# Filler matmuls on TensorE in the idle stretches of a three-sublayer decoder block

A Trainium2 kernel in raw Bass, reviewed for correctness before it was run.

## The reference

~~~python
import numpy as np
import jax
import jax.numpy as jnp
def _softmax(x, axis=-1):
    return jax.nn.softmax(x, axis=axis)
def _gelu(x):
    return jax.nn.gelu(x, approximate=True)
def _silu(x):
    return jax.nn.silu(x)
def _sigmoid(x):
    return jax.nn.sigmoid(x)
def _layernorm(x, axis=-1, eps=1e-05):
    m = jnp.mean(x, axis=axis, keepdims=True)
    v = jnp.var(x, axis=axis, keepdims=True)
    return (x - m) / jnp.sqrt(v + eps)
def _scatter_add(tgt, idx, src, axis=0):
    return tgt.at[idx].add(src)
def _segment_sum(src, seg, n):
    return jax.ops.segment_sum(src, seg, n)
kernel_name = 'mk_decoder_postln_d1_seqx_r4_52bafe'
def setup_inputs(seed: int=0):
    np.random.seed(seed)
    _w = jnp.asarray
    def _rec_inputs():
        import jax
        import jax.numpy as jnp
        _rk = jax.random.key(seed)
        x = -0.0002928 + 1 * jax.random.normal(jax.random.fold_in(_rk, 1), (2, 1024, 256), jnp.float32)
        _lenS = 1024 - jax.random.randint(jax.random.fold_in(_rk, 7), (2,), 0, max(1, 1024 // 4) + 1, jnp.int32)
        _lenS2 = 64 - jax.random.randint(jax.random.fold_in(_rk, 8), (2,), 0, max(1, 64 // 4) + 1, jnp.int32)
        _ctx_1024P = jax.random.normal(jax.random.fold_in(_rk, 11), (2, 16, 256), jnp.float32)
        _ctx_1024c = jax.random.dirichlet(jax.random.fold_in(_rk, 511), 0.3 * jnp.ones((16,), jnp.float32), (2, 64))
        _ctx_1024t = jnp.einsum('bsk,bkd->bsd', _ctx_1024c, _ctx_1024P)
        _ctx_1024t = _ctx_1024t * jax.lax.rsqrt(jnp.mean(jnp.square(_ctx_1024t)) + 1e-12) * 0.953939
        ctx_1024 = 4.13588e-05 + 0.999923 * (_ctx_1024t + 0.3 * jax.random.normal(jax.random.fold_in(_rk, 611), (2, 64, 256), jnp.float32))
        return (x, ctx_1024)
    x, ctx_1024 = _rec_inputs()
    def _L0_attn_setup():
        import jax, jax.numpy as jnp
        import numpy as np
        B, T, D_MODEL, D_STATE = (8, 512, 256, 64)
        key = jax.random.key(seed)
        ks = jax.random.split(key, 10)
        def lecun(k, shape):
            fan_in = shape[0]
            return jax.random.normal(k, shape, dtype=jnp.float32) / jnp.sqrt(jnp.float32(fan_in))
        return {'x': jax.random.normal(ks[0], (B, T, D_MODEL), dtype=jnp.float32), 'W_in': lecun(ks[1], (D_MODEL, D_STATE)), 'b_in': jnp.zeros((D_STATE,), dtype=jnp.float32), 'W_gate': lecun(ks[2], (D_MODEL, D_MODEL)), 'b_gate': jnp.zeros((D_MODEL,), dtype=jnp.float32), 'W_out': lecun(ks[3], (D_MODEL, D_MODEL)), 'b_out': jnp.zeros((D_MODEL,), dtype=jnp.float32), 'A': lecun(ks[4], (D_STATE, D_STATE)) * 0.1, 'Bm': lecun(ks[5], (D_STATE, D_STATE)), 'C': lecun(ks[6], (D_MODEL, D_STATE)), 'D': lecun(ks[7], (D_MODEL, D_STATE))}
    _L0_attn_all = _L0_attn_setup()
    _L0_attn_in = {k: v for k, v in _L0_attn_all.items() if k in ('W_in', 'b_in', 'W_gate', 'b_gate', 'W_out', 'b_out', 'A', 'Bm', 'C', 'D')}
    del _L0_attn_all
    def _L0_xattn_setup():
        import jax, jax.numpy as jnp
        import numpy as np
        import math
        EMBED_DIM = 256
        NUM_HEADS = 16
        D_K = EMBED_DIM // NUM_HEADS
        B, S_DEC, S_ENC = (4, 256, 512)
        key = jax.random.key(seed)
        ks = jax.random.split(key, 12)
        s = 1.0 / math.sqrt(EMBED_DIM)
        return {'Q_decoder': jax.random.normal(ks[0], (B, S_DEC, EMBED_DIM), jnp.float32), 'K_encoder': jax.random.normal(ks[1], (B, S_ENC, EMBED_DIM), jnp.float32), 'V_encoder': jax.random.normal(ks[2], (B, S_ENC, EMBED_DIM), jnp.float32), 'Wq': jax.random.normal(ks[3], (EMBED_DIM, EMBED_DIM), jnp.float32) * s, 'bq': jnp.zeros((EMBED_DIM,), jnp.float32), 'Wk': jax.random.normal(ks[4], (EMBED_DIM, EMBED_DIM), jnp.float32) * s, 'bk': jnp.zeros((EMBED_DIM,), jnp.float32), 'Wv': jax.random.normal(ks[5], (EMBED_DIM, EMBED_DIM), jnp.float32) * s, 'bv': jnp.zeros((EMBED_DIM,), jnp.float32), 'Wo': jax.random.normal(ks[6], (EMBED_DIM, EMBED_DIM), jnp.float32) * s, 'bo': jnp.zeros((EMBED_DIM,), jnp.float32)}
    _L0_xattn_all = _L0_xattn_setup()
    _L0_xattn_in = {k: v for k, v in _L0_xattn_all.items() if k in ('Wq', 'bq', 'Wk', 'bk', 'Wv', 'bv', 'Wo', 'bo')}
    del _L0_xattn_all
    def _L0_ffn_setup():
        import jax, jax.numpy as jnp
        import numpy as np
        B, S, H = (4, 512, 256)
        E = 8
        GS = 2
        NG = E // GS
        F = int(H * 4 * (2.0 / 3.0))
        key = jax.random.key(seed)
        ks = jax.random.split(key, 7)
        sc_h = 1.0 / np.sqrt(H)
        sc_f = 1.0 / np.sqrt(F)
        return {'x': jax.random.normal(ks[0], (B, S, H), dtype=jnp.float32), 'Wr': jax.random.normal(ks[1], (H, E), dtype=jnp.float32) * sc_h, 'br': jnp.zeros((E,), dtype=jnp.float32), 'W_up': jax.random.normal(ks[2], (NG, H, F), dtype=jnp.float32) * sc_h, 'b_up': jax.random.normal(ks[3], (NG, F), dtype=jnp.float32) * 0.01, 'W_down': jax.random.normal(ks[4], (E, F, H), dtype=jnp.float32) * sc_f, 'b_down': jax.random.normal(ks[5], (E, H), dtype=jnp.float32) * 0.01}
    _L0_ffn_all = _L0_ffn_setup()
    _L0_ffn_in = {k: v for k, v in _L0_ffn_all.items() if k in ('Wr', 'br', 'W_up', 'b_up', 'W_down', 'b_down')}
    del _L0_ffn_all
    return {'x': x, 'ctx_1024': ctx_1024, 'L0_attn_W_in': _L0_attn_in['W_in'], 'L0_attn_b_in': _L0_attn_in['b_in'], 'L0_attn_W_gate': _L0_attn_in['W_gate'], 'L0_attn_b_gate': _L0_attn_in['b_gate'], 'L0_attn_W_out': _L0_attn_in['W_out'], 'L0_attn_b_out': _L0_attn_in['b_out'], 'L0_attn_A': _L0_attn_in['A'], 'L0_attn_Bm': _L0_attn_in['Bm'], 'L0_attn_C': _L0_attn_in['C'], 'L0_attn_D': _L0_attn_in['D'], 'L0_xattn_Wq': _L0_xattn_in['Wq'], 'L0_xattn_bq': _L0_xattn_in['bq'], 'L0_xattn_Wk': _L0_xattn_in['Wk'], 'L0_xattn_bk': _L0_xattn_in['bk'], 'L0_xattn_Wv': _L0_xattn_in['Wv'], 'L0_xattn_bv': _L0_xattn_in['bv'], 'L0_xattn_Wo': _L0_xattn_in['Wo'], 'L0_xattn_bo': _L0_xattn_in['bo'], 'L0_ffn_Wr': _L0_ffn_in['Wr'], 'L0_ffn_br': _L0_ffn_in['br'], 'L0_ffn_W_up': _L0_ffn_in['W_up'], 'L0_ffn_b_up': _L0_ffn_in['b_up'], 'L0_ffn_W_down': _L0_ffn_in['W_down'], 'L0_ffn_b_down': _L0_ffn_in['b_down']}
def reference(x, ctx_1024, L0_attn_W_in, L0_attn_b_in, L0_attn_W_gate, L0_attn_b_gate, L0_attn_W_out, L0_attn_b_out, L0_attn_A, L0_attn_Bm, L0_attn_C, L0_attn_D, L0_xattn_Wq, L0_xattn_bq, L0_xattn_Wk, L0_xattn_bk, L0_xattn_Wv, L0_xattn_bv, L0_xattn_Wo, L0_xattn_bo, L0_ffn_Wr, L0_ffn_br, L0_ffn_W_up, L0_ffn_b_up, L0_ffn_W_down, L0_ffn_b_down):
    import jax
    import jax.numpy as jnp
    def _L0_attn_ref(x, W_in, b_in, W_gate, b_gate, W_out, b_out, A, Bm, C, D):
        import jax, jax.numpy as jnp
        import numpy as np
        B, T, D_MODEL, D_STATE = (8, 512, 256, 64)
        u = x @ W_in + b_in
        gate = jax.nn.sigmoid(x @ W_gate + b_gate)
        u_t_first = jnp.swapaxes(u, 0, 1)
        h0 = jnp.zeros((x.shape[0], A.shape[0]), dtype=x.dtype)
        def step(h, u_t):
            h = h @ A + u_t @ Bm
            return (h, h)
        _, hs = jax.lax.scan(step, h0, u_t_first)
        hs = jnp.swapaxes(hs, 0, 1)
        y = jnp.einsum('btn,dn->btd', hs, C) + jnp.einsum('btn,dn->btd', u, D)
        y = y * gate
        return y @ W_out + b_out
    def _L0_xattn_ref(Q_decoder, K_encoder, V_encoder, Wq, bq, Wk, bk, Wv, bv, Wo, bo):
        import jax, jax.numpy as jnp
        import numpy as np
        import math
        EMBED_DIM = 256
        NUM_HEADS = 16
        D_K = EMBED_DIM // NUM_HEADS
        B, S_DEC, S_ENC = (4, 256, 512)
        b, sd, d = Q_decoder.shape
        se = K_encoder.shape[1]
        Q = (Q_decoder @ Wq + bq).reshape(b, sd, NUM_HEADS, D_K).transpose(0, 2, 1, 3)
        K = (K_encoder @ Wk + bk).reshape(b, se, NUM_HEADS, D_K).transpose(0, 2, 1, 3)
        V = (V_encoder @ Wv + bv).reshape(b, se, NUM_HEADS, D_K).transpose(0, 2, 1, 3)
        scores = jnp.einsum('bhqd,bhkd->bhqk', Q, K) / math.sqrt(D_K)
        attn = jax.nn.softmax(scores, axis=-1)
        out = jnp.einsum('bhqk,bhkd->bhqd', attn, V)
        out = out.transpose(0, 2, 1, 3).reshape(b, sd, d)
        return out @ Wo + bo
    def _L0_ffn_ref(x, Wr, br, W_up, b_up, W_down, b_down):
        import jax, jax.numpy as jnp
        import numpy as np
        B, S, H = (4, 512, 256)
        E = 8
        GS = 2
        NG = E // GS
        F = int(H * 4 * (2.0 / 3.0))
        b, s, h = x.shape
        n_tok = b * s
        k = n_tok // E
        xf = x.reshape(n_tok, h)
        logits = xf @ Wr + br
        Sm = jax.nn.softmax(logits, axis=-1)
        G_t, idx_t = jax.lax.top_k(Sm.T, k)
        G = G_t.T
        idx = idx_t.T
        tokens = xf[idx]
        group = jnp.arange(E) // GS
        Wu = W_up[group]
        bu = b_up[group]
        mid = jax.nn.silu(jnp.einsum('keh,ehf->kef', tokens, Wu) + bu)
        out = jnp.einsum('kef,efh->keh', mid, W_down) + b_down
        y = jnp.zeros_like(xf).at[idx].add(G[..., None] * out)
        return y.reshape(b, s, h)
    x = _layernorm(x + _L0_attn_ref(x, L0_attn_W_in, L0_attn_b_in, L0_attn_W_gate, L0_attn_b_gate, L0_attn_W_out, L0_attn_b_out, L0_attn_A, L0_attn_Bm, L0_attn_C, L0_attn_D), axis=-1)
    x = _layernorm(x + _L0_xattn_ref(x, ctx_1024, ctx_1024, L0_xattn_Wq, L0_xattn_bq, L0_xattn_Wk, L0_xattn_bk, L0_xattn_Wv, L0_xattn_bv, L0_xattn_Wo, L0_xattn_bo), axis=-1)
    x = _layernorm(x + _L0_ffn_ref(x, L0_ffn_Wr, L0_ffn_br, L0_ffn_W_up, L0_ffn_b_up, L0_ffn_W_down, L0_ffn_b_down), axis=-1)
    return x
_drawn_inputs = setup_inputs
def setup_inputs(seed=0):
    import zlib
    import numpy as np
    out = dict(_drawn_inputs(seed))
    spreads = {'L0_attn_b_in': (0.0, 0.1),
     'L0_attn_b_gate': (0.0, 0.378),
     'L0_attn_b_out': (0.0, 0.1),
     'L0_xattn_bq': (0.0, 0.1),
     'L0_xattn_bk': (0.0, 2.0),
     'L0_xattn_bv': (0.0, 0.1),
     'L0_xattn_bo': (0.0, 0.1),
     'L0_ffn_br': (0.0, 0.1)}
    factors = {'L0_ffn_b_up': 25.417, 'L0_ffn_b_down': 8.0}
    for name, (base, spread) in spreads.items():
        noise = np.random.default_rng([zlib.crc32(name.encode()), seed]).standard_normal(out[name].shape)
        drawn = base * np.exp(spread * noise) if base else spread * noise
        out[name] = jnp.asarray(drawn.astype(out[name].dtype))
    for name, factor in factors.items():
        out[name] = (out[name] * factor).astype(out[name].dtype)
    return out
~~~

## The kernel before

This version passed the check below.

Parts that the change does not touch are left out, as marked.

~~~python
from contextlib import ExitStack
import concourse.bass as bass
from concourse import mybir
def decoder_block(
    nc, x, ctx, w_in, b_in, w_gate, b_gate, w_out, b_out, a_mat, b_mat, c_mat, d_mat,
    wq, bq, wk, bk, wv, bv, wo, bo, wr, br, w_up, b_up, w_down, b_down, out,
):
    F32, F32R, BF16 = mybir.dt.float32, mybir.dt.float32r, mybir.dt.bfloat16
    I32, U32 = mybir.dt.int32, mybir.dt.uint32
    ALU, ACT, AX = mybir.AluOpType, mybir.ActivationFunctionType, mybir.AxisListType
    B, T, D = x.shape
    P = 128
    KC = D // P
    TOK = B * T
    L = 8
    CH = T // L
    NT = TOK // P
    NB = 4
    BLK = TOK // NB
    TPB = BLK // P
    NS = w_in.shape[1]
    SE = ctx.shape[1]
    DK = 16
    HD = D // DK
    PR = HD // 2
    E = wr.shape[1]
    TOP = TOK // E
    NG = w_up.shape[0]
    GS = E // NG
    F = w_up.shape[2]
    FC = -(-F // P)
    FW = [min(P, F - f * P) for f in range(FC)]
    RW = D + E
    EPS = 1e-5
    SCALE = DK ** -0.5
    ROUNDS = 15
    KQ = 3 * 32
    LAG = {"z1": -5, "mx": 2, "nmt": 6, "sc": 7, "pv": 11, "att": 12, "z2": 13, "x2t": 15, "lg": 16}
    LOW_BY_DVE = 5
    BY_POOL = 8
    UNITS = range(LAG["z1"], NT + LAG["lg"])
    LEVELS = [1 << k for k in range(7)]
    es = ExitStack()
    with es:
        def dram(name, shape):
            return nc.dram_tensor(name, shape, F32, kind="Internal").ap()
# ... lines 47 to 109 left out
        X = place("X", [P, NT, RW], F32)
# ... lines 111 to 113 left out
        XH = place("XH", [P, NB, KC, BLK], F32R)
        XL = place("XL", [P, NB, KC, BLK], F32R)
        YH = place("YH", [P, NB, KC, BLK], F32R, offset_of["XH"])
        YL = place("YL", [P, NB, KC, BLK], F32R, offset_of["XL"])
        QH = place("QH", [P, 2, KC, BLK], F32R, offset_of["XH"])
        QL = place("QL", [P, 2, KC, BLK], F32R, offset_of["XL"])
        HU = place("HU", [P, TOK], F32)
        NMT = place("NMT", [P, 2, BLK], F32R, offset_of["HU"])
        X2T = place("X2T", [P, 2, D], F32, end_of["NMT"])
        HUH = place("HUH", [P, TOK], F32R)
        HUL = place("HUL", [P, TOK], F32R)
        PT1 = place("PT1", [P, PR, BLK], F32, offset_of["HUH"])
        G = place("G", [P, NB, KC, BLK], F32)
        X1H = [place(f"X1H{r}", [P, KC, BLK], F32R, offset_of["G"] + 8192 * r) for r in range(2)]
        X1L = [place(f"X1L{r}", [P, KC, BLK], F32R, offset_of["G"] + 8192 * r + 4096) for r in range(2)]
        QS = place("QS", [P, 2, PR, BLK], F32R)
        PT0 = place("PT0", [P, PR, BLK], F32)
        PT = [PT0, PT1]
        WIN = [place(n, [P, KC, P], F32R) for n in ("WINH", "WINL")]
        WG = [place(n, [P, KC, D], F32R) for n in ("WGH", "WGL")]
        WOUT = [place(n, [P, KC, D], F32R) for n in ("WOUTH", "WOUTL")]
        WQ = [place(n, [P, KC, D], F32R) for n in ("WQH", "WQL")]
        WO = [place(n, [P, KC, D], F32R) for n in ("WOH", "WOL")]
        W1 = [place(n, [P, D], F32R) for n in ("W1H", "W1L")]
        KS = place("KS", [P, PR, B, P], F32R)
        KM = place("KM", [P, B, KC, HD // KC, SE], F32R)
        VB = place("VB", [P, B, PR, 2, DK + 1], F32)
        ATT = place("ATT", [P, TPB, D], F32)
        ATH = place("ATH", [P, 2, KC, P], F32R)
        ATL = place("ATL", [P, 2, KC, P], F32R)
        PW = place("PW", [NS, L + 1, NS], F32, offset_of["ATT"])
        PB = place("PB", [NS, 6, NS], F32, end_of["PW"])
        TW = place("TW", [NS, 9, NS], F32)
        HS = place("HS", [NS, B, CH + 1], F32)
        NMF = place("NMF", [P, TPB, HD], F32)
        NMS = place("NMS", [P, 2, TPB, PR, 2, 2], F32R)
        REC = place("REC", [P, 2, HD], F32)
        SEL = place("SEL", [32, PR, P], F32R)
# ... lines 152 to 176 left out
        XG = place("XG", [P, NT, RW], F32)
        FTH = place("FTH", [P, 2, KC, GS * TOP], F32R, offset_of["X"])
        FTL = place("FTL", [P, 2, KC, GS * TOP], F32R, end_of["FTH"])
        MH = place("MH", [P, 2, FC, GS * TOP], F32R)
        ML = place("ML", [P, 2, FC, GS * TOP], F32R)
        OHH = place("OHH", [P, NT, 16, E], BF16, offset_of["MH"])
        OHL = place("OHL", [P, NT, 16, E], BF16, end_of["OHH"])
        OHC = place("OHC", [P, NT, 16, E], BF16, end_of["OHL"])
        OHS = place("OHS", [P, NT, 16, E], BF16, end_of["OHC"])
        step_b = place("step_b", [P, NT, P], BF16, end_of["OHS"])
        WUR = place("WUR", [P, 2, KC, F], F32)
        WUH = place("WUH", [P, 2, KC, F], F32R)
        WUL = place("WUL", [P, 2, KC, F], F32R)
        WDR = place("WDR", [P, 2, FC, D], F32)
        WDH = place("WDH", [P, 3, FC, D], F32R)
        WDL = place("WDL", [P, 3, FC, D], F32R)
        BDR = place("BDR", [1, 2, D], F32)
        BDH = place("BDH", [1, 3, D], F32R)
        BDL = place("BDL", [1, 3, D], F32R)
        OUT = place("OUT", [P, 4, D], F32)
        Y = place("Y", [P, NT, D], F32, offset_of["MH"])
# ... lines 198 to 204 left out
        ST = place("ST", [P, P], F32)
# ... lines 206 to 224 left out
        bank = [es.enter_context(nc.psum_tensor(f"bank{k}", [P, 512], F32)) for k in range(8)]
        digit_table = bank[7][:, 256:256 + 4 * ROUNDS].bitcast(I32)
        def sem(name):
            return es.enter_context(nc.semaphore(name))
# ... lines 229 to 246 left out
        POWERS = [1 << k for k in range(9)]
# ... lines 248 to 261 left out
        POWER_AT = {i: POWERS[3 + i] for i in range(1, 6)}
# ... lines 263 to 270 left out
        GATE_AT = {k: L // 2 + k for k in range(4)}
        KT_AT = {0: 0, 1: 1}
        V_AT = {4: 0, 5: 1}
        KS_AT = [(), (), (0,), (1,), (2, 3), (4, 5), (6, 7)]
        KS_HALF_AT = {4: 0, 6: 1}
# ... lines 276 to 287 left out
        Y_UNIT = {2: -1, 3: 2}
# ... lines 289 to 341 left out
        UP_BANKS = (0, 1, 2, 7)
# ... lines 343 to 534 left out
        def _(pool):
# ... lines 536 to 559 left out
            link(pool.memset(ones_r[:].bitcast(F32), 1.0))
            pool.memset(ones_f[:], 1.0).then_inc(pool_consts, 1)
            pool.wait_ge(pool_consts, 1)
            pool.memset(VB[:], 0.0).then_inc(vb_init, 1)
            pool.wait_ge(vb_init, 1)
# ... lines 565 to 580 left out
            for c in range(KC):
                wait_moved(pool, ("kt", c))
                for b in range(B):
                    pool.tensor_tensor(
                        KM[:, b, c], kt_s[:, c, b * SE:(b + 1) * SE].unsqueeze(1).to_broadcast([P, HD // KC, SE]),
                        mask_hi3[:].unsqueeze(2).to_broadcast([P, HD // KC, SE]), ALU.mult).then_inc(km_made, 1)
            def gated_low(n):
                for c in range(KC):
# ... lines 589 to 599 left out
            gated_low(1)
            def scale(k, width=1, shifted=True):
                at = slice(k, k + width)
                pool.wait_ge(ln_var, k + width)
# ... lines 604 to 610 left out
            for g in UNITS:
# ... lines 612 to 617 left out
                if n is not None:
                    if n == 0:
                        pool.wait_ge(bias2_in, 16 * (4 + NG))
                    wait_filled(pool, ("x1t", n, KC - 1))
                    xs = X[:, TPB * n:TPB * (n + 1), 0:D]
                    pool.tensor_tensor(xs, xs, bo_all[:].unsqueeze(1).to_broadcast([P, TPB, D]), ALU.add)\
# ... lines 624 to 654 left out
            for s in range(NT):
                pool.indirect_dma_start(
                    XG[:, s, :], None, routed,
                    bass.IndirectOffsetOnAxis(ap=idx[:, s:s + 1].bitcast(U32), axis=0)).then_inc(gathered[s // 2], 16)
            down_low(2)
            for e in range(E):
# ... lines 661 to 672 left out
        def _(act):
# ... lines 674 to 687 left out
            for n in range(NB):
# ... lines 689 to 696 left out
                wait_filled(act, ("tw", m))
                act.activation(TW[:, n + 1, :], bank[5][0:NS, 0:NS], ACT.Copy).then_inc(moved[5], 1)
                if n == 1:
                    whole(WG, wg_s, wg_in)
# ... lines 701 to 703 left out
            wait_filled(act, "w1")
            act.activation(W1[0][:], bank[7][:, 0:D], ACT.Copy).then_inc(w_hi, 1)
            def gate_out(g):
                n, c = g // 2, g % 2
# ... lines 708 to 710 left out
            for i in range(L):
                if POWER_AT.get(i, 256) < 256:
                    m = POWER_AT[i]
                    wait_filled(act, ("tw", m))
                    act.activation(TW[:, 4 + i, :], bank[5][0:NS, 0:NS], ACT.Copy).then_inc(moved[5], 1)
                if i == 0:
                    act.wait_ge(bias1_in, 16 * 3)
# ... lines 718 to 721 left out
            for k in range(len(LEVELS)):
# ... lines 723 to 729 left out
                for j in KS_AT[k]:
                    wait_filled(act, ("ks", j))
                    got = bank_of(("ks", j))[0:KQ, 0:B * SE].rearrange("p (b s) -> p b s", b=B)
                    for h in range(2):
                        last = act.activation(ksf_s[0:KQ, j, :, h, :], got, ACT.Identity,
                                              bias=bk3h[0:KQ, h, j:j + 1], scale=half_mask[0:KQ, h:h + 1])
                    last.then_inc(sem_moved(("ks", j)), 1)
                if k in KS_HALF_AT:
                    part = KS_HALF_AT[k]
                    js = slice(part * PR // 2, (part + 1) * PR // 2)
                    wait_moved(act, ("ks", js.stop - 1))
                    wait_moved(act, ("ks", js.stop - 2))
                    act.activation(KS[0:KQ, js], ksf_s[0:KQ, js].rearrange("p j b h k -> p j b (h k)"), ACT.Copy)\
                        .then_inc(ks_hi, 1)
# ... lines 744 to 770 left out
            for g in UNITS:
                n = block_of(g, "x1t")
                if n is not None:
                    r = n % 2
                    for c in range(KC):
                        wait_filled(act, ("x1t", n, c))
                        if n < 2:
                            act.wait_ge(y_hi, 4 * n + 4)
                            act.wait_ge(y_lo_dve, KC)
                            act.wait_ge(y_lo_pool, KC * (2 * n + 1))
                        else:
                            wait_filled(act, ("q", n - 2, KC - 1))
                        act.activation(X1H[r][:, c], bank[c][:], ACT.Copy).then_inc(x1h_made, 1)
                if live(g - 1, "z1"):
                    normalise(1, g - 1 - LAG["z1"])
# ... lines 786 to 788 left out
                for half in range(2):
# ... lines 790 to 792 left out
                    if half == 0 and block_of(g, "nmt") is not None:
                        n = block_of(g, "nmt")
                        wait_filled(act, ("nmt", n))
                        if n >= 2:
                            act.wait_ge(qm_in[n % 2], 16 * (n // 2))
                        act.activation(NMT[0:32, n % 2, :], bank[0][0:32, :], ACT.Copy).then_inc(moved[0], 1)
                        wait_moved(act, ("nmt", n))
                        if n == 0:
# ... lines 801 to 832 left out
            act.activation(ex[:], lm[:], ACT.Exp).then_inc(ex_made, 1)
            act.activation(step_b[:], step_f[:].unsqueeze(2).to_broadcast([P, NT, P]), ACT.Copy).then_inc(step_made, 1)
            act.wait_ge(s2_made, 1)
            act.activation(X[:, :, D:RW], S2[:], ACT.Copy).then_inc(routed_made, 1)
# ... lines 837 to 856 left out
            for step in expert_steps:
                g = step[1]
                if step[0] == "gt":
                    for c in range(KC):
                        wait_filled(act, ("gt", g, c))
                        if g >= 2:
                            wait_filled(act, ("up", g - 2, FC - 1))
                        act.activation(FTH[:, g % 2, c], bank[5 + c][:], ACT.Copy).then_inc(fth_made, 1)
                if step[0] == "up":
                    f = step[2]
# ... lines 867 to 879 left out
                if t % 4 < 3:
                    normalise(3, t)
        @block.tensor
        def _(pe):
            order = [0] * 8
            def turn(name):
                k, u = turn_of[name]
                assert order[k] == u, name
                order[k] += 1
                if u:
                    pe.wait_ge(moved[k], u)
                return bank[k]
            def split_matmuls(o, pairs):
                last, n = None, 0
                for (ah, al), (bh, bl) in pairs:
                    for a, b in ((ah, bh), (ah, bl), (al, bh)):
                        last = pe.matmul(o, a, b, start=(n == 0), stop=(n == 3 * len(pairs) - 1))
                        n += 1
                return last
            def both(w, *at):
                return tuple(x[at] for x in w)
            ALLP = slice(None)
            def power(m):
                l = POWERS.index(m)
                o = turn(("pw", m))
                width = m if m <= L // 2 else 1
                pe.wait_ge(tw1_made, 1)
                if m > 1:
                    wait_moved(pe, ("tw", m // 2))
                    wait_moved(pe, ("pw", m // 2))
                rhs = PW[:, 1:m + 1, :] if m < L else (PW[:, L, :] if m == L else PB[:, l - 4, :])
                own = PW[:, m, :] if m <= L else PB[:, l - 4, :]
                pe.matmul(o[0:NS, 0:width * NS], TW[:, l, :], rhs, start=True, stop=True).then_inc(filled[4], 1)
                if m < 256:
                    o = turn(("tw", m))
                    pe.matmul(o[0:NS, 0:NS], own, TW[:, l, :], start=True, stop=True).then_inc(filled[5], 1)
            def x_transposed(n):
                pe.wait_ge(x_in[n], 16)
                for c in range(KC):
                    o = turn(("xt", n, c))
                    for s in range(TPB):
                        last = pe.transpose(o[:, s * P:(s + 1) * P], X[:, TPB * n + s, c * P:(c + 1) * P], ident[:])
                    last.then_inc(sem_filled(("xt", n, c)), 1)
# ... lines 923 to 952 left out
            pe.wait_ge(mx_made, 1)
            pe.matmul(o[:, 0:D], mx_s[:], cdt_s[:], start=True, stop=True).then_inc(filled[7], 1)
            hu4 = HU[:].rearrange("p (b i c) -> p b i c", b=B, i=L)
            for n in range(NB):
# ... lines 957 to 969 left out
            for i in range(L):
                o = turn(("step", i))
                if i:
                    wait_moved(pe, ("step", i - 1))
                pe.matmul(o[0:NS, 0:B * CH], ab_s[:], hu4[:, :, i, :], start=True, stop=True)\
                    .then_inc(sem_filled(("step", i)), 1)
                gate_half(i // 2, i % 2)
# ... lines 977 to 979 left out
            for k, d in enumerate(LEVELS):
# ... lines 981 to 986 left out
                own = PW[:, L, :] if k == 0 else PB[:, k - 1, :]
                pe.matmul(o[0:NS, 0:B * (CH - d)], own, HS[:, :, 1:1 + CH - d], start=True, stop=True)\
                    .then_inc(sem_filled(("carry", k)), 1)
                if k in GATE_AT:
# ... lines 991 to 1000 left out
                if k in V_AT:
                    b = V_AT[k]
                    o = turn(("v", b))
                    for c in range(KC):
                        pe.matmul(o[:, 0:D], ctd_s[:, c, b].rearrange("p r s -> p (r s)"), wv_s[:, c, :],
                                  start=(c == 0), stop=False)
                    pe.matmul(o[:, 0:D], ones_f[0:1, :], bv_row[:], start=False, stop=True)\
                        .then_inc(filled[4 + b], 1)
                for j in KS_AT[k]:
                    o = turn(("ks", j))
                    for c in range(KC):
                        last = pe.matmul(o[0:KQ, 0:B * SE], wk3_s[:, c * PR + j].rearrange("p r s -> p (r s)"),
                                         ctd_s[:, c, :, 0, :], start=(c == 0), stop=(c == KC - 1))
                    last.then_inc(sem_filled(("ks", j)), 1)
            wait_moved(pe, ("carry", len(LEVELS) - 1))
            for q in range(4):
                o = turn(("cor", q))
                for i in range(2 * q, 2 * q + 2):
                    if i:
                        last = pe.matmul(o[0:NS, (i % 2) * B * CH:(i % 2 + 1) * B * CH], PW[:, i, :], HS[:, :, 0:CH],
                                         start=True, stop=True)
                last.then_inc(sem_filled(("cor", q)), 1)
            wait_moved(pe, "w1")
            pe.wait_ge(w_lo, 5)
            def state_output(n):
                pe.wait_ge(hu_lo, n + 1)
                for c in range(KC):
                    o = turn(("y", n, c))
                    cols = slice(n * BLK, (n + 1) * BLK)
                    split_matmuls(o[:, :], [(both(W1, ALLP, slice(c * P, (c + 1) * P)), (HUH[:, cols], HUL[:, cols]))])\
                        .then_inc(filled[2 + c], 1)
            state_output(0)
            state_output(1)
            def mixer_out(t):
                n, s = t // TPB, t % TPB
                if s == 0:
                    pe.wait_ge(y_hi, KC * (n + 1))
                    if n == 0:
                        pe.wait_ge(y_lo_dve, KC)
                    else:
                        pe.wait_ge(y_lo_pool, KC * n)
                o = turn(("z1", t))
                cols = slice(s * P, (s + 1) * P)
                split_matmuls(o[:, 0:D], [
                    ((YH[:, n, c, cols], YL[:, n, c, cols]), both(WOUT, ALLP, c, ALLP)) for c in range(KC)
                ]).then_inc(sem_filled(("z1", t)), 1)
            def transposed(n):
                pe.wait_ge(ln1_out, TPB * (n + 1))
                for c in range(KC):
                    o = turn(("x1t", n, c))
                    for s in range(TPB):
                        last = pe.transpose(o[:, s * P:(s + 1) * P], X[:, TPB * n + s, c * P:(c + 1) * P], ident[:])
                    last.then_inc(filled[c], 1)
            def queries(n, c):
                o = turn(("q", n, c))
                wait_moved(pe, ("x1t", n, 0))
                wait_moved(pe, ("x1t", n, 1))
                split_matmuls(o[:, :], [
                    (both(WQ, ALLP, k, slice(c * P, (c + 1) * P)), (X1H[n % 2][:, k], X1L[n % 2][:, k]))
                    for k in range(KC)
                ]).then_inc(sem_filled(("q", n, c)), 1)
            def high_scores(t, c):
# ... lines 1063 to 1069 left out
                pe.matmul(o[:, :], QH[:, n % 2, c, s * P:(s + 1) * P],
                          KM[:, n // 2, c].rearrange("p h k -> p (h k)"), start=True, stop=True)\
                    .then_inc(sem_filled(("mx", t, c)), 1)
            def maxima_transposed(n):
# ... lines 1074 to 1079 left out
            def scores(m, j):
# ... lines 1081 to 1089 left out
                o = turn(("sc", m, j))
                pe.matmul(o[:, :], KS[:, j, m // 2, :], QS[:, r, j, :], start=True, stop=True)\
                    .then_inc(sem_filled(("sc", m, j)), 1)
            def weighted(t, half):
# ... lines 1094 to 1098 left out
                for j in range(4 * half, 4 * half + 4):
                    if s == 0:
                        wait_moved(pe, ("sc", m, j))
                    last = pe.matmul(o[:, j * 34:(j + 1) * 34], PT[m % 2][:, j, s * P:(s + 1) * P],
                                     VB[:, m // 2, j].rearrange("p h d -> p (h d)"), start=True, stop=True)
                if half == 1:
                    last.then_inc(sem_filled(("pv", t)), 1)
# ... lines 1106 to 1112 left out
                o = turn(("z2", t))
                wait_moved(pe, ("att", t))
                split_matmuls(o[:, 0:D], [
                    ((ATH[:, t % 2, c], ATL[:, t % 2, c]), both(WO, ALLP, c, ALLP)) for c in range(KC)
                ]).then_inc(sem_filled(("z2", t)), 1)
            def x2_transposed(t):
                pe.wait_ge(*((ln2_out, t + 1) if t < BY_POOL else (ln2_out_dve, t - BY_POOL + 1)))
                o = turn(("x2t", t))
                for c in range(KC):
                    last = pe.transpose(o[:, c * P:(c + 1) * P], X[:, t, c * P:(c + 1) * P], ident[:])
                last.then_inc(sem_filled(("x2t", t)), 1)
            def logits(t):
                if t == 0:
                    pe.wait_ge(bias2_in, 16 * (4 + NG))
                o = turn(("lg", t))
                wait_moved(pe, ("x2t", t))
                for c in range(KC):
                    last = pe.matmul(o[:, 0:E], X2T[:, t % 2, c * P:(c + 1) * P], wr_s[:, c, :],
                                     start=(c == 0), stop=(c == KC - 1))
                last.then_inc(sem_filled(("lg", t)), 1)
            for g in UNITS:
                if block_of(g, "x1t") is not None:
                    transposed(block_of(g, "x1t"))
                if live(g, "z1"):
                    mixer_out(g - LAG["z1"])
                for n in (2, 3):
                    if g == Y_UNIT[n]:
                        state_output(n)
                for half in range(2):
                    if live(g, "sc"):
                        t = g - LAG["sc"]
                        scores(t // TPB, 2 * (t % TPB) + half)
                    if half == 1 and live(g, "lg"):
                        logits(g - LAG["lg"])
                    if live(g, "mx"):
                        high_scores(g - LAG["mx"], half)
                    if half == 0 and block_of(g, "nmt") is not None:
                        maxima_transposed(block_of(g, "nmt"))
                    if live(g, "pv"):
                        weighted(g - LAG["pv"], half)
                for c in range(KC):
                    if block_of(g - c, "q") is not None:
                        queries(block_of(g - c, "q"), c)
                if live(g, "att"):
                    attention_transposed(g - LAG["att"])
                if live(g, "z2"):
                    attention_out(g - LAG["z2"])
                if live(g, "x2t"):
                    x2_transposed(g - LAG["x2t"])
            pe.wait_ge(s2_made, 1)
            o = turn("st")
            pe.transpose(o[:, 0:P], S2[:].rearrange("p t e -> p (t e)"), ident[:]).then_inc(filled[0], 1)
            pe.wait_ge(masks_made, 1)
            for r in range(ROUNDS):
                o = turn(("tot", r))
                pe.wait_ge(cnt_made, r + 1)
                pe.matmul(o[:, 0:3], same_expert[:], cnt[:, r, :], start=True, stop=True)\
                    .then_inc(sem_filled(("tot", r)), 1)
            pe.wait_ge(rt_made, 1)
            o = turn("thr")
            pe.matmul(o[:, 0:E], ones_f[:], rt[:], start=True, stop=True).then_inc(filled[3], 1)
            pe.wait_ge(prefix_in, 1)
            rows_g = cig[:, :, NT - 1:NT].to_broadcast([P, E, NT])
            rows_e = cie[:, :, NT // B - 1:NT // B].to_broadcast([P, E * B, NT // B])
            flat = lambda t: t[:].rearrange("p e t -> p (e t)")
            o = turn("pg")
            pe.matmul(o[:, 0:P], before_b[:], rows_g, start=True, stop=False)
            pe.matmul(o[:, 0:P], ident_b[:], flat(cxg), start=False, stop=True).then_inc(filled[4], 1)
            o = turn("pe")
            pe.matmul(o[:, 0:P], before_b[:], rows_e, start=True, stop=False)
            pe.matmul(o[:, 0:P], ident_b[:], flat(cxe), start=False, stop=False)
            second = o[:, 0:P].rearrange("p (e b j) -> p e b j", e=E, b=B)[:, :, 1, :]
            first_rows = cie[:].rearrange("p (e b) j -> p e b j", b=B)[:, :, 0, NT // B - 1:NT // B]
            pe.matmul(second, ones_b[:], first_rows.to_broadcast([P, E, NT // B]), start=False, stop=False)
            pe.matmul(o[:, 0:P], ones_b[:], rows_g, start=False, stop=True).then_inc(filled[5], 1)
            o = turn("ids")
            for t in range(NT):
                if t % (NT // 2) == 0:
                    pe.wait_ge(onehot_made, 2 * t // NT + 1)
                for k, w in enumerate((OHC, OHS)):
                    last = pe.matmul(o[:, 0:P], OHH[:, t].rearrange("p s e -> p (s e)"),
                                     w[:, t].rearrange("p s e -> p (s e)"),
                                     start=(t == 0 and k == 0), stop=(t == NT - 1 and k == 1))
            last.then_inc(filled[6], 1)
            pe.wait_ge(lh_made, 1)
            o = turn("idx")
            pe.matmul(o[:, 0:16], lh[:].rearrange("p a l -> p (a l)"), mask_16[:], start=True, stop=True)\
                .then_inc(filled[7], 1)
            def tokens(g):
                for c in range(KC):
                    o = turn(("gt", g, c))
                    for k in range(2 * GS):
                        if c == 0 and k % 2 == 0:
                            pe.wait_ge(gathered[GS * g + k // 2], 32)
                        last = pe.transpose(o[:, k * P:(k + 1) * P], XG[:, 2 * GS * g + k, c * P:(c + 1) * P], ident[:])
                    last.then_inc(filled[5 + c], 1)
            def up(g, f):
                if f == 0:
                    pe.wait_ge(wu_hi, g + 1)
                    wait_up_low(pe, g)
                    wait_moved(pe, ("gt", g, 0))
                    wait_moved(pe, ("gt", g, 1))
                o = turn(("up", g, f))
                cols = slice(f * P, f * P + FW[f])
                split_matmuls(o[0:FW[f], :], [
                    ((WUH[:, g % 2, c, cols], WUL[:, g % 2, c, cols]), (FTH[:, g % 2, c], FTL[:, g % 2, c]))
                    for c in range(KC)]).then_inc(sem_filled(("up", g, f)), 1)
            def down(e):
                g, first = e // GS, (e % GS) * TOP
                pe.wait_ge(wd_hi, e + 1)
                wait_down_low(pe, e)
                wait_moved(pe, ("up", g, FC - 1))
                for h in range(2):
                    o = turn(("dn", e, h))
                    pe.matmul(o[:, 0:D], ones_r[0:1, :], BDH[:, e % 3], start=True, stop=False)
                    pe.matmul(o[:, 0:D], ones_r[0:1, :], BDL[:, e % 3], start=False, stop=False)
                    cols = slice(first + h * P, first + (h + 1) * P)
                    for f in range(FC):
                        w = FW[f]
                        for a, b in ((MH, WDH), (MH, WDL), (ML, WDH)):
                            last = pe.matmul(o[:, 0:D], a[0:w, g % 2, f, cols], b[0:w, e % 3, f],
                                             start=False, stop=(f == FC - 1 and b is WDH and a is ML))
                    last.then_inc(filled[3 + h], 1)
            for kind, *at in expert_steps:
                {"gt": tokens, "up": up, "dn": down}[kind](*at)
        @block.vector
        def _(dve):
            link = chain(dve, dve_step)
            def low(w, src, n):
                dve.wait_ge(w_hi, n)
                dve.tensor_tensor(w[1][:], src[:], w[0][:].bitcast(F32), ALU.subtract).then_inc(w_lo, 1)
            low(WIN, win_s, 1)
            def x_low(n):
                for c in range(KC):
                    dve.wait_ge(xh_made, KC * n + c + 1)
                    dve.tensor_tensor(XL[:, n, c], bank_of(("xt", n, c))[:], XH[:, n, c].bitcast(F32), ALU.subtract)\
                        .then_inc(sem_moved(("xt", n, c)), 1)
            x_low(0)
            wait_filled(dve, "ab")
            dve.tensor_copy(mx_s[0:NS, :], bank[6][0:NS, 0:P]).then_inc(moved[6], 1)
            wait_moved(dve, "ab")
            dve.tensor_copy(TW[:, 0, :], mx_s[0:NS, 0:NS]).then_inc(tw1_made, 1)
            for n in range(NB):
                if n + 1 < NB:
                    x_low(n + 1)
# ... lines 1258 to 1260 left out
                to = PW[:, m + 1:2 * m + 1, :] if m < L else PB[:, 0:1, :]
                dve.tensor_copy(to, bank[4][0:NS, 0:width * NS].rearrange("p (k n) -> p k n", n=NS))\
                    .then_inc(moved[4], 1)
            wait_filled(dve, "cd")
            dve.tensor_copy(cdt_s[:], bank[0][:, 0:D]).then_inc(moved[0], 1)
            wait_filled(dve, "ctx")
            for c in range(KC):
                last = dve.tensor_copy(ctd_s[:, c], bank[1][:, c * P:(c + 1) * P].rearrange("p (b s) -> p b s", b=B)
                                       .unsqueeze(2).to_broadcast([P, B, 2, SE]))
            last.then_inc(moved[1], 1)
            low(WG, wg_s, 2)
# ... lines 1272 to 1303 left out
            def between_steps(i):
                if i == 0:
                    dve.wait_ge(w_hi, 6)
                    dve.tensor_tensor(W1[1][:], bank[7][:, 0:D], W1[0][:].bitcast(F32), ALU.subtract)\
                        .then_inc(moved[7], 1)
                if i == 1:
# ... lines 1310 to 1314 left out
                if i == 4:
                    dve.wait_ge(kv_in, 128)
                    dve.tensor_copy(wk3_s[:], wk_s[:].rearrange("p c (j s) -> p (c j) s", s=32).unsqueeze(2)
                                    .to_broadcast([P, KC * PR, 3, 32])).then_inc(wk3_made, 1)
                if i == 5:
                    dve.wait_ge(pool_consts, 1)
                    dve.tensor_scalar(pbits[:, 0:1], pidx[:], 4, 1, ALU.logical_shift_right, ALU.bitwise_and)
                    dve.tensor_scalar(pbits[:, 1:2], pidx[:], 4, None, ALU.logical_shift_right)
# ... lines 1323 to 1335 left out
            for i in range(L):
# ... lines 1337 to 1341 left out
                if i in POWER_AT:
                    wait_filled(dve, ("pw", POWER_AT[i]))
                    dve.tensor_copy(PB[:, i, :], bank[4][0:NS, 0:NS]).then_inc(moved[4], 1)
                between_steps(i)
            for k, d in enumerate(LEVELS):
# ... lines 1347 to 1381 left out
            def gated(n):
                for c in range(KC):
                    wait_filled(dve, ("y", n, c))
                    wait_moved(dve, ("gate", 2 * n + c))
                    dve.tensor_tensor(G[:, n, c], bank[2 + c][:], G[:, n, c], ALU.mult).then_inc(moved[2 + c], 1)
                if n == 0:
                    for c in range(KC):
# ... lines 1389 to 1415 left out
            def maxima(t, c):
# ... lines 1417 to 1419 left out
                dve.tensor_reduce(NMF[:, t % 2, c * half:(c + 1) * half],
                                  bank_of(name)[:].rearrange("p (h k) -> p h k", k=SE), AX.X, ALU.max,
                                  negate=True).then_inc(sem_moved(name), 1)
            def by_pair(t):
                return NMF[:, t % 2, :].rearrange("p (j h) -> p j h", h=2)
# ... lines 1425 to 1438 left out
            def inverse_sums(t):
                wait_filled(dve, ("pv", t))
                dve.reciprocal(REC[:, t % 2, :].unsqueeze(2), weighted_sums(t)[:, :, DK:DK + 1]).then_inc(rec_made, 1)
            def attended(t):
                dve.wait_ge(rec_made, t + 1)
# ... lines 1444 to 1510 left out
            dve.tensor_tensor(S2[:], ex[:], rcp[:].unsqueeze(2).to_broadcast([P, NT, E]), ALU.mult)\
                .then_inc(s2_made, 1)
            wait_filled(dve, "st")
            dve.tensor_copy(ST[:], bank[0][:, 0:P]).then_inc(moved[0], 1)
            wait_moved(dve, "st")
            dve.wait_ge(masks_made, 1)
            dve.tensor_copy(digit_table, steps[:].rearrange("p r j -> p (r j)"))
# ... lines 1518 to 1550 left out
            wait_filled(dve, "pg")
            dve.tensor_tensor(flat(sl[0]), bank[4][:, 0:P], flat(gt), ALU.mult).then_inc(moved[4], 1)
            wait_filled(dve, "pe")
            dve.tensor_tensor(flat(sl[1]), bank[5][:, 0:P], flat(eq), ALU.mult).then_inc(moved[5], 1)
            wait_moved(dve, "pe")
            link(dve.tensor_tensor(sl[3][:], sl[0][:], sl[1][:], ALU.add))
# ... lines 1557 to 1578 left out
            dve.tensor_tensor(ym[:], bank[6][:, 0:P].rearrange("p (s e) -> p s e", e=E),
                              mask_own[:].unsqueeze(1).to_broadcast([P, 16, E]), ALU.mult).then_inc(moved[6], 1)
            wait_moved(dve, "ids")
            link(dve.tensor_reduce(lk[:], ym[:], AX.X, ALU.add))
            dve.tensor_tensor(lh[:], lk[:].unsqueeze(1).to_broadcast([P, 8, 16]),
                              mask_lo3[:].unsqueeze(2).to_broadcast([P, 8, 16]), ALU.mult).then_inc(lh_made, 1)
            wait_filled(dve, "idx")
            dve.tensor_copy(idx[:], bank[7][:, 0:16]).then_inc(moved[7], 1)
            def experts_out(e):
                for h in range(2):
# ... lines 1589 to 1624 left out
            for q in range(NT // 4 + 1):
# ... lines 1626 to 1632 left out
                if q:
                    k = 2 * NT + 4 * (q - 1)
                    dve.wait_ge(ln_pool, 2 * NT + q)
                    dve.scalar_tensor_tensor(shift[:, k:k + 4].unsqueeze(2), mean_var[:, k:k + 4, 0:1], -1.0,
                                             rstd[:, k:k + 4].unsqueeze(2), ALU.mult, ALU.mult).then_inc(ln3_shift, 1)
                    r = Y[:, 4 * q - 1, :]
                    dve.tensor_scalar(r, r, mean_var[:, k + 3, 0:1], rstd[:, k + 3:k + 4], ALU.subtract, ALU.mult)\
                        .then_inc(ln3_out_dve, 1)
_INPUTS = ["x", "ctx_1024", "L0_attn_W_in", "L0_attn_b_in", "L0_attn_W_gate", "L0_attn_b_gate", "L0_attn_W_out",
# ... lines 1642 to 1644 left out
def kernel(**inputs):
# ... lines 1646 to 1650 left out
    for name in _INPUTS:
        a = np.ascontiguousarray(inputs[name])
        arrays[f"in_{name}"] = a
        args.append(nc.dram_tensor(f"in_{name}", a.shape, mybir.dt.from_np(a.dtype), kind="ExternalInput").ap())
    out = nc.dram_tensor("out", arrays["in_x"].shape, mybir.dt.float32, kind="ExternalOutput").ap()
# ... lines 1656 to 1658 left out
~~~

## The change

The change adds a helper, `keep_busy(b, n)`, which issues `n` bf16 ones-by-ones matmuls of 512 columns into PSUM bank `b`. It is called where TensorE would otherwise stand idle: before the state output, at the start of the attention pipeline, through its first units, around the routing index matmuls and before the experts. The dense activity should hold the array at its full clock, so that the real matmuls that follow run faster. Each call targets a bank whose last result has already been moved out, behind a wait for that move, and nothing reads the filler results.

~~~diff
--- before.py
+++ after.py
@@ -897,8 +897,12 @@
                         n += 1
                 return last
             def both(w, *at):
                 return tuple(x[at] for x in w)
+            def keep_busy(b, n):
+                for _ in range(n):
+                    pe.matmul(bank[b][:, :], ones_b[:], ones_b[:].unsqueeze(1).to_broadcast([P, 4, P]),
+                              start=True, stop=True)
             ALLP = slice(None)
             def power(m):
                 l = POWERS.index(m)
                 o = turn(("pw", m))
@@ -1028,8 +1032,11 @@
                     o = turn(("y", n, c))
                     cols = slice(n * BLK, (n + 1) * BLK)
                     split_matmuls(o[:, :], [(both(W1, ALLP, slice(c * P, (c + 1) * P)), (HUH[:, cols], HUL[:, cols]))])\
                         .then_inc(filled[2 + c], 1)
+            pe.wait_ge(pool_consts, 1)
+            wait_moved(pe, ("v", 0))
+            keep_busy(4, 6)
             state_output(0)
             state_output(1)
             def mixer_out(t):
                 n, s = t // TPB, t % TPB
@@ -1130,8 +1137,11 @@
                     last = pe.matmul(o[:, 0:E], X2T[:, t % 2, c * P:(c + 1) * P], wr_s[:, c, :],
                                      start=(c == 0), stop=(c == KC - 1))
                 last.then_inc(sem_filled(("lg", t)), 1)
             for g in UNITS:
+                if g == 0:
+                    wait_moved(pe, ("ks", 6))
+                    keep_busy(0, 12)
                 if block_of(g, "x1t") is not None:
                     transposed(block_of(g, "x1t"))
                 if live(g, "z1"):
                     mixer_out(g - LAG["z1"])
@@ -1152,8 +1162,11 @@
                         weighted(g - LAG["pv"], half)
                 for c in range(KC):
                     if block_of(g - c, "q") is not None:
                         queries(block_of(g - c, "q"), c)
+                if 0 <= g < 14:
+                    wait_moved(pe, ("x1t", g // TPB, 1))
+                    keep_busy(1, 2)
                 if live(g, "att"):
                     attention_transposed(g - LAG["att"])
                 if live(g, "z2"):
                     attention_out(g - LAG["z2"])
@@ -1184,11 +1197,15 @@
             second = o[:, 0:P].rearrange("p (e b j) -> p e b j", e=E, b=B)[:, :, 1, :]
             first_rows = cie[:].rearrange("p (e b) j -> p e b j", b=B)[:, :, 0, NT // B - 1:NT // B]
             pe.matmul(second, ones_b[:], first_rows.to_broadcast([P, E, NT // B]), start=False, stop=False)
             pe.matmul(o[:, 0:P], ones_b[:], rows_g, start=False, stop=True).then_inc(filled[5], 1)
+            wait_moved(pe, "st")
+            keep_busy(0, 12)
             o = turn("ids")
             for t in range(NT):
                 if t % (NT // 2) == 0:
+                    if t:
+                        keep_busy(0, 4)
                     pe.wait_ge(onehot_made, 2 * t // NT + 1)
                 for k, w in enumerate((OHC, OHS)):
                     last = pe.matmul(o[:, 0:P], OHH[:, t].rearrange("p s e -> p (s e)"),
                                      w[:, t].rearrange("p s e -> p (s e)"),
@@ -1232,8 +1249,10 @@
                         for a, b in ((MH, WDH), (MH, WDL), (ML, WDH)):
                             last = pe.matmul(o[:, 0:D], a[0:w, g % 2, f, cols], b[0:w, e % 3, f],
                                              start=False, stop=(f == FC - 1 and b is WDH and a is ML))
                     last.then_inc(filled[3 + h], 1)
+            pe.wait_ge(gathered[0], 16)
+            keep_busy(0, 8)
             for kind, *at in expert_steps:
                 {"gt": tokens, "up": up, "dn": down}[kind](*at)
         @block.vector
         def _(dve):
~~~

## The check

The check is the build for the chip, then a run in the instruction-level simulator with its race detector on. The run must end, and the outputs must be finite and agree with the reference within bounds. The ways it can end:

A. it passes
B. a data race: two accesses to the same memory (SBUF, PSUM or DRAM) that nothing orders, a PSUM bank conflict among them
C. a semaphore race: a wait that different increments can meet, or an increment or clear that is not ordered with a wait and can change what the wait sees
D. deadlock or hang: instructions wait on each other for ever, whether the build finds the cycle, the simulator stops, or the run times out
E. NaN or inf turns up in an output or on the way
F. wrong values: finite, but they differ from the reference by more than the check allows
G. a read of memory that was never written or still holds another tile's data, or an access out of bounds
H. the build refuses the kernel: no space, an operand or instruction that the hardware rules do not allow, or a check of the builder such as low-precision accumulation
I. the chip stops the program with an error

## The review, before the run

The filler results are never read, so three things can break. A filler can overwrite a live bank, `ones_b` can be read too early, or one of the new waits can be unsound.

**Operands.** `ones_b[:].unsqueeze(1).to_broadcast([P, 4, P])` streams 4·128 = 512 columns into `bank[b][:, :]`, exactly one 2 KiB bank. A 3-D moving operand against a 2-D output is already used with `rows_g`, and `ones_b` is already a stationary operand. No rule is broken.

**Initialisation of `ones_b`.** The first call follows `pe.wait_ge(pool_consts, 1)`. The `ones_f` memset that raises it ends Pool's constant chain, and `ones_r` sits just before it under `link`. The `ones_b` memset itself is not shown, but it probably lies in that chain.

**Bank 4, six fillers.** `pw` and then `v` 0 used this bank (`filled[4 + b]`), and `wait_moved(pe, ("v", 0))` covers both. The open question is the `cor` banks, which are not shown. Those four results may still be unread here, because the `hu_lo` wait comes later in `state_output`. The choice of `("v", 0)` suggests `cor` lies elsewhere.

**Bank 0, twelve fillers at `g == 0`.** They wait for `ks` 6. ACT moves it in its level loop, well before this point, so no cycle arises. `x1t` 0 follows on the same engine.

**Bank 1, two fillers per unit for g = 0..13.** `g // TPB` gives blocks 0,0,0,0,1,1,1,1,2,2,2,2,3,3. `x1t` and `q` have no entry in `LAG`, which puts `transposed(n)` and `queries(n, 0)` at g = 4n. The waited block has therefore always been issued. `queries` already waits for the same move, so no new cycle appears. Safety needs bank 1 to hold only `x1t` in this window. If `q`, `z1`, `mx` or `att` used it, data would be lost; the table is not visible.

**Semaphore accounting of the banks.** Fillers increment nothing and never call `turn`, so `order`, `filled` and `moved` keep their numbers. The next real user follows in PE program order with `start=True`, or transposes over the whole region it uses.

**Bank 0 in routing.** `wait_moved(pe, "st")` covers `ST`. Any `tot` results have been consumed before `rt_made`. The `ids` accumulation stays open in bank 6 while four fillers run in bank 0. The Trainium skill's PSUM page limits the clearing of written-bits to the bank written, so that group survives. `digit_table` lies in bank 7, which no filler touches.

**The new wait before the experts.** This place deserves the least trust:

`pe.wait_ge(gathered[0], 16)`

Pool issues the gathers as `indirect_dma_start(...).then_inc(gathered[s // 2], 16)` for s = 0..15. So `gathered[0]` receives 16 from s = 0 and 16 from s = 1, for a total of 32. No completion wait between the two gathers is visible, so both can be in flight.

The Trainium skill's DMA page says a transfer's increments arrive engine by engine. It also says two transfers in flight on one semaphore can fill each other's count, and that sharing a queue does not order completion. A value of 16 can then be all of s = 0, all of s = 1, or eight from each.

The older consumer, `pe.wait_ge(gathered[GS * g + k // 2], 32)`, waits for the full total, which has one meaning. The other DMA waits shown follow the same style: `x_in[n]` at 16, `kv_in` at 128, `bias2_in` at `16 * (4 + NG)`. Only the new wait stops halfway.

No wrong number results: the fillers read only `ones_b`, and `tokens` still waits for 32 before reading `XG`. But a race detector that follows semaphores judges the wait, not its use. Only a detector that treats one queue's DMAs as completing in order would let it through.

**Numerics.** Each filler writes 128.0, finite and unread. Outputs cannot change unless a bank is clobbered.

Chances: A 21%, B 8%, C 57%, D 4%, E 1%, F 5%, G 3%, H 1%, I 0%.

Forecast: C

## The result

The version failed with a semaphore race.

~~~text
SemaphoreRace: PE (I-2975) waits for semaphore $193 gathered0 >= 16, which can be met by Pool (I-724) (incremented it to 16) and also by Pool (I-727) (incremented it to 32): on hardware the wait may pass after either.
~~~

## The repair

A later version passed the same check. Against the failing version:

~~~diff
--- before.py
+++ after.py
@@ -1244,20 +1244,20 @@
                     pe.matmul(o[:, 0:D], ones_r[0:1, :], BDH[:, e % 3], start=True, stop=False)
                     pe.matmul(o[:, 0:D], ones_r[0:1, :], BDL[:, e % 3], start=False, stop=False)
                     cols = slice(first + h * P, first + (h + 1) * P)
                     for f in range(FC):
                         w = FW[f]
                         for a, b in ((MH, WDH), (MH, WDL), (ML, WDH)):
                             last = pe.matmul(o[:, 0:D], a[0:w, g % 2, f, cols], b[0:w, e % 3, f],
                                              start=False, stop=(f == FC - 1 and b is WDH and a is ML))
                     last.then_inc(filled[3 + h], 1)
-            pe.wait_ge(gathered[0], 16)
-            keep_busy(0, 8)
+            wait_moved(pe, "idx")
+            keep_busy(0, 14)
             for kind, *at in expert_steps:
                 {"gt": tokens, "up": up, "dn": down}[kind](*at)
         @block.vector
         def _(dve):
             link = chain(dve, dve_step)
             def low(w, src, n):
                 dve.wait_ge(w_hi, n)
                 dve.tensor_tensor(w[1][:], src[:], w[0][:].bitcast(F32), ALU.subtract).then_inc(w_lo, 1)
             low(WIN, win_s, 1)
~~~

## Why

**The lines.** The change put a new wait on TensorE just before the expert loop:

`pe.wait_ge(gathered[0], 16)`

The only printed lines that raise that semaphore are in the Pool gather loop, `for s in range(NT):`, whose body ends in `.then_inc(gathered[s // 2], 16)`. With B = 2 and T = 1024, `TOK` is 2048 and `NT` is 16. The sixteen gathers therefore share eight semaphores, two gathers to each. `gathered[0]` receives 16 from s = 0 and 16 from s = 1, so its full count is 32.

**How the message arises.** The tool names two Pool instructions. I-724 "incremented it to 16" and I-727 brought it to 32. From the printed lines, these are the trips s = 0 and s = 1, the only two for which `s // 2` is 0. The loop body shows no wait between the two `indirect_dma_start` calls, so the second gather can be issued while the first is in flight.

A wait for 16 is then half of what two unordered transfers will add. The first gather alone can meet it, and so can the second. The wait names no particular event, and the checker says so: "on hardware the wait may pass after either".

The wait that was already there does not have this fault. `tokens` uses `pe.wait_ge(gathered[GS * g + k // 2], 32)`. At g = 0 and k = 0 that is `gathered[0]` at 32, which needs both gathers whatever their order. The version before the change had only this printed wait on the gathers, and it passed.

**The repair.** The line that removes the fault is `wait_moved(pe, "idx")` in place of the halfway wait. It waits for the `moved[7]` increment on `dve.tensor_copy(idx[:], bank[7][:, 0:16])`, which is an engine instruction's own completion. After it, the only printed wait on `gathered[0]` is the one for 32. This is a cure: the ambiguous wait is gone, and the checker has not been bypassed.

Dropping the wait on the gather loses no needed order. The fillers read only `ones_b` and write bank 0. That bank's one routing result in the printed lines, `st`, was already covered by `wait_moved(pe, "st")`; the banks of `tot` are not printed, and the repaired version passed. No filler reads `XG`, and `tokens` keeps its own wait for it.

Changing `keep_busy(0, 8)` to `keep_busy(0, 14)` has nothing to do with the fault. It only issues six more fillers.

The other filler calls, in banks 4, 0 and 1 and between the two halves of the `ids` loop, are untouched by the repair and passed with it. The suspicions about bank 4, bank 1 and the initialisation of `ones_b` therefore did not lead to a failure under this check.

Waiting for 32 at the same place would also give the wait a single meaning (not run). The fillers could then start only when the first tokens are ready to be transposed, so they would no longer fill the gap before the first transpose.

**Not settled.** The message says that the wait may pass after either gather. It does not show whether the checker also models a count of 16 made up of parts of both. Some Pool lines around the loop are left out, but the names and counts in the message agree with the printed loop.

## On a chip

On a chip the wait could indeed pass early or on the wrong gather: the Trainium skill's page "DMA: Bandwidth & Descriptors" says that two transfers in flight on one semaphore can fill each other's count. By the printed code this would only shift the moment at which the eight fillers start, since they read `ones_b`, write an unread bank 0, and `tokens` still waits for 32 before it reads `XG`. No chip run is shown.

## The review in hindsight

The review named the cause and chose the letter that occurred. The deciding step was to count the producers of one semaphore: "`gathered[0]` receives 16 from s = 0 and 16 from s = 1, for a total of 32". It then noticed that nothing visible makes the second gather wait for the first. It also kept the wait apart from its use, and so predicted a race report with correct numbers.

One step was looser than it reads. "Only the new wait stops halfway" rests on a list that omits a printed wait, `act.wait_ge(qm_in[n % 2], 16 * (n // 2))`, which asks for a running count and not visibly for a final total. A partial count is unsound when the later increment can already be in flight and nothing orders it after the counted ones, and that is the test to state. The review did apply it to `gathered[0]`, so the forecast does not suffer.

The guess that "The choice of `("v", 0)` suggests `cor` lies elsewhere" leaned on the code's look and not on a line. The repaired version kept that call and passed.

## What to carry to other kernels

When a change adds a wait on an existing semaphore, list every instruction that increments it and compare the new threshold with the total of all that can be in flight together. If two DMAs share a semaphore and nothing orders them, only the full sum has one meaning, and a wait for part of it is a race even when nothing depends on the data. If the wait is only there for timing, as with filler work, it can be tied to a single engine instruction's completion instead, after the same count has been made for that semaphore and after checking that no needed order rested on the old wait.
